# A change to a kernel

A Trainium2 kernel in Tile for eight cores. Each change is traced through the code before it is run; then its result is given, and at the end why.

## The inputs

From the reference program:

~~~python
kernel_name = 'mk_prb_d1_jaxref_r8_197b30'
_drawn_inputs = setup_float32
def setup_float32(seed: int=0):
    np.random.seed(seed)
    _w = jnp.asarray
    def _L0_attn_setup():
        import jax, jax.numpy as jnp
        import numpy as np
        import math
        HIDDEN = 128
        HEADS = 16
        HEAD_DIM = HIDDEN // HEADS
        key = jax.random.key(0)
        ks = jax.random.split(key, 7)
        B, S = (2, 256)
        scale = 1.0 / math.sqrt(HIDDEN)
        return {'x': jax.random.normal(ks[0], (B, S, HIDDEN), dtype=jnp.float32), 'Wq': jax.random.normal(ks[1], (HIDDEN, HIDDEN), dtype=jnp.float32) * scale, 'Wk': jax.random.normal(ks[2], (HIDDEN, HIDDEN), dtype=jnp.float32) * scale, 'Wv': jax.random.normal(ks[3], (HIDDEN, HIDDEN), dtype=jnp.float32) * scale, 'Wo': jax.random.normal(ks[4], (HIDDEN, HIDDEN), dtype=jnp.float32) * scale, 'quantum_phase': jax.random.normal(ks[5], (HEADS, HEAD_DIM), dtype=jnp.float32), 'quantum_amplitude': jnp.ones((HEADS, HEAD_DIM), dtype=jnp.float32)}
    _L0_attn_in = _L0_attn_setup()
    def _L0_ffn_setup():
        import jax, jax.numpy as jnp
        import numpy as np
        TOP_K = 2
        key = jax.random.key(0)
        k1, k2, k3, k4 = jax.random.split(key, 4)
        B, S, H, F, E = (2, 256, 128, 352, 8)
        hidden_states = jax.random.normal(k1, (B, S, H), dtype=jnp.float32)
        wqkv = jax.random.normal(k2, (3 * E, H), dtype=jnp.float32) * 0.02
        w1 = jax.random.normal(k3, (E, 2 * F, H), dtype=jnp.float32) * 0.02
        w2 = jax.random.normal(k4, (E, H, F), dtype=jnp.float32) * 0.02
        return {'hidden_states': hidden_states, 'wqkv': wqkv, 'w1': w1, 'w2': w2}
    _L0_ffn_in = _L0_ffn_setup()
    _d = {'L0_attn_x': _L0_attn_in['x'], 'L0_attn_Wq': _L0_attn_in['Wq'], 'L0_attn_Wk': _L0_attn_in['Wk'], 'L0_attn_Wv': _L0_attn_in['Wv'], 'L0_attn_Wo': _L0_attn_in['Wo'], 'L0_attn_quantum_phase': _L0_attn_in['quantum_phase'], 'L0_attn_quantum_amplitude': _L0_attn_in['quantum_amplitude'], 'L0_ffn_wqkv': _L0_ffn_in['wqkv'], 'L0_ffn_w1': _L0_ffn_in['w1'], 'L0_ffn_w2': _L0_ffn_in['w2']}
    _x0 = _d['L0_attn_x']
    _d['L0_attn_x'] = jax.random.normal(jax.random.fold_in(jax.random.key(0), 1), (1, 2048, 128), dtype=_x0.dtype)
    del _x0
    return _d
def setup_float32(seed=0):
    import zlib
    import numpy as np
    out = dict(_drawn_inputs(seed))
    spreads = {'L0_attn_quantum_amplitude': (1.0, 0.6)}
    factors = {'L0_attn_Wq': 3.564,
     'L0_attn_Wk': 3.18,
     'L0_attn_quantum_phase': 3.175,
     'L0_ffn_wqkv': 8.0,
     'L0_ffn_w1': 8.0,
     'L0_ffn_w2': 8.0}
    for name, (base, spread) in spreads.items():
        noise = np.random.default_rng([zlib.crc32(name.encode()), seed]).standard_normal(out[name].shape)
        drawn = base * np.exp(spread * noise) if base else spread * noise
        out[name] = jnp.asarray(drawn.astype(out[name].dtype))
    for name, factor in factors.items():
        out[name] = (out[name] * factor).astype(out[name].dtype)
    return out
def setup_inputs():
    return {k: jnp.asarray(v).astype(jnp.bfloat16) for k, v in setup_float32(0).items()}
~~~

## The kernel

This version passes the check below.

~~~python
import contextlib
import math
import numpy as np
import ml_dtypes
import concourse.bass as bass
import concourse.tile as tile
from concourse import mybir
F32 = mybir.dt.float32
F16 = mybir.dt.float16
BF = mybir.dt.bfloat16
I32 = mybir.dt.int32
OP = mybir.AluOpType
AF = mybir.ActivationFunctionType
AX = mybir.AxisListType
CORES = ("core_a", "core_b", "hbm")
ALL = [list(range(8))]
S = 2048
T = 16
OFF = 64.0
MS = 64.0
def input_shard_spec():
    return {
        "L0_attn_Wq": (None, CORES),
        "L0_attn_Wk": (None, CORES),
        "L0_attn_Wv": (None, CORES),
        "L0_attn_quantum_phase": (CORES, None),
        "L0_attn_quantum_amplitude": (CORES, None),
        "L0_ffn_w1": (CORES, None, None),
        "L0_ffn_w2": (CORES, None, None),
    }
NB, NP = 8, 8
def bc(ap, axis, n):
    a = ap.unsqueeze(axis)
    shape = list(a.shape)
    shape[axis] = n
    return a.to_broadcast(shape)
def kernel(tc: tile.TileContext, ins: dict, outs: list) -> None:
    nc = tc.nc
    x = ins["L0_attn_x"]
    out = outs[0]
    w1, w2, wqkv = ins["L0_ffn_w1"], ins["L0_ffn_w2"], ins["L0_ffn_wqkv"]
    Wo = ins["L0_attn_Wo"]
    tok = (np.arange(128)[:, None] * T + np.arange(T)[None, :]).astype(np.float64)
    ang = 2 * np.pi * tok / S
    sel_np = np.zeros((128, 18))
    for g in range(4):
        for d in range(9):
            sel_np[32 * g + d, 9 * (g % 2) + d] = 1.0
    tri_np = np.broadcast_to(np.tril(np.ones((8, 8)), -1).reshape(1, 64), (128, 64))
    c32_np = np.concatenate([np.cos(ang), np.sin(ang), np.eye(128), sel_np, tri_np], 1).astype(np.float32)
    sh = np.zeros((128, 128))
    sh[(np.arange(128) + 1) % 128, np.arange(128)] = 1.0
    c16_np = np.concatenate([
        np.eye(128).astype(ml_dtypes.bfloat16).view(np.uint16),
        (np.eye(128) - 1.0 / 128).astype(ml_dtypes.bfloat16).view(np.uint16),
        np.eye(128).astype(np.float16).view(np.uint16),
        sh.astype(np.float16).view(np.uint16)], 1).view(ml_dtypes.bfloat16)
    d32 = nc.inline_tensor(c32_np, name="c_f32")
    d16 = nc.inline_tensor(c16_np, name="c_b16")
    ET = mybir.EngineType
    with contextlib.ExitStack() as es:
        P = es.enter_context(tc.sbuf_pool(name="main", bufs=1))
        WK = es.enter_context(tc.sbuf_pool(name="work", bufs=2))
        PS = es.enter_context(tc.psum_pool(name="psS", bufs=2))
        PA = es.enter_context(tc.psum_pool(name="psA", bufs=1))
        PM = es.enter_context(tc.psum_pool(name="psM", bufs=3))
        es.enter_context(tc.manual_schedule(engines={ET.PE, ET.Activation, ET.DVE, ET.SP}))
        def misc(shape, dt):
            return PM.tile(shape, dt, name="m", tag="m")
        xs = P.tile([128, T + 2, 128], BF, name="xs")
        xv = x.rearrange("o (p t) h -> (o p) t h", t=T)
        ph = P.tile([128, 16], BF, name="ph")
        am = P.tile([128, 16], BF, name="am")
        c16 = P.tile([128, 512], BF, name="c16")
        c32 = P.tile([128, 242], F32, name="c32")
        wn = P.tile([128, 3, 16], BF, name="wn")
        nc.scalar.dma_start(out=ph[:], in_=ins["L0_attn_quantum_phase"].rearrange("h d -> (h d)").partition_broadcast(128))
        nc.scalar.dma_start(out=c16[:], in_=d16[:])
        nc.scalar.dma_start(out=am[:], in_=ins["L0_attn_quantum_amplitude"].rearrange("h d -> (h d)").partition_broadcast(128))
        for q in range(4):
            nc.sync.dma_start(out=xs[:, 4 * q:4 * q + 4, :], in_=xv[:, 4 * q:4 * q + 4, :])
        for i, n in enumerate(("q", "k", "v")):
            nc.gpsimd.dma_start(out=wn[:, i, :], in_=ins["L0_attn_W" + n][:, :])
        pid = nc.sync.partition_id()
        nc.sync.dma_start(out=xs[:, T:T + 2, :], in_=xv[:, bass.ds(pid * 2, 2), :])
        xo = xs[:, T:T + 2, :]
        nc.sync.dma_start(out=c32[:], in_=d32[:])
        w1n = P.tile([88, 8, 128], BF, name="w1n")
        w2n = P.tile([128, 352], BF, name="w2n")
        nc.sync.dma_start(out=w1n[:], in_=w1[0, :, :].rearrange("(c p) h -> p c h", p=88))
        nc.sync.dma_start(out=w2n[:], in_=w2[0, :, :])
        wr = P.tile([24, 128], BF, name="wr")
        nc.sync.dma_start(out=wr[:], in_=wqkv[:, :])
        wo = P.tile([128, 128], BF, name="wo")
        nc.sync.dma_start(out=wo[:], in_=Wo[:, :])
        idb, cmat, idh, shm = c16[:, 0:128], c16[:, 128:256], c16[:, 256:384].bitcast(F16), c16[:, 384:512].bitcast(F16)
        cs = c32[:, 0:32].rearrange("p (a t) -> p a t", a=2)
        idf, sel, tri = c32[:, 32:160], c32[:, 160:178], c32[:, 178:242].rearrange("p (a b) -> p a b", a=8)
        KN = P.tile([128, T, 2, 32], F16, name="KN")
        QN = P.tile([128, T, 2, 2, 32], F16, name="QN")
        V = P.tile([128, T, 2, 32], F16, name="V")
        KS = P.tile([128, 2, 32], F16, name="KS")
        WS = P.tile([128, 1088], BF, name="WS")
        U32 = mybir.dt.uint32
        flat = lambda t: t[:].rearrange("p t h d -> p (t h d)").bitcast(U32)
        nc.vector.memset(flat(KN), 0)
        nc.vector.memset(QN[:].rearrange("p t r h d -> p (t r h d)").bitcast(U32), 0)
        nc.vector.memset(KS[:].rearrange("p h d -> p (h d)").bitcast(U32), 0)
        nc.vector.memset(KN[:, :, :, 0:1], MS)
        nc.gpsimd.memset(flat(V), 0)
        nc.gpsimd.memset(V[:, :, :, 8:9], 1.0)
        nc.gpsimd.memset(WS[96:128, 960:1088], 0.0)
        nc.scalar.preload_act_table(AF.Sin)
        mo = P.tile([128, 4, 16], F32, name="mo")
        RND = 1.5 * 2.0 ** 23
        nc.vector.tensor_scalar(mo[:, 0, :], ph[:], 1.0 / (2 * math.pi), 0.25, OP.mult, OP.add)
        nc.vector.tensor_scalar(mo[:, 1, :], mo[:, 0, :], RND, -RND, OP.add, OP.add)
        nc.vector.tensor_tensor(mo[:, 2, :], mo[:, 0, :], mo[:, 1, :], OP.subtract)
        nc.scalar.activation(mo[:, 3, :], mo[:, 2, :], AF.Sin, scale=6.283185)
        xT = P.tile([128, T, 128], BF, name="xT")
        st = P.tile([128, T + 2, 6], F32, name="st")
        def xq(q, eng):
            pt = misc([128, 4, 128], BF)
            for t in range(4):
                nc.tensor.transpose(pt[:, t, :], xs[:, 4 * q + t, :], idb)
            eng(xT[:, 4 * q:4 * q + 4, :], pt[:])
        def stats(t0, t1):
            for t in range(t0, t1):
                nc.vector.bn_stats(st[:, t, :], xs[:, t, :])
        nc.scalar.preload_act_table(AF.Sqrt)
        xq(0, nc.scalar.copy)
        stats(0, 4)
        xq(1, nc.scalar.copy)
        stats(4, 8)
        mod2 = P.tile([128, 2, 16], F32, name="mod2")
        nc.vector.scalar_tensor_tensor(mod2[:, 0, :], mo[:, 3, :], 8.0 ** -0.25, am[:], OP.mult, OP.mult)
        nc.vector.scalar_tensor_tensor(mod2[:, 1, :], mo[:, 3, :], 2.0 ** -0.5, am[:], OP.mult, OP.mult)
        xq(2, nc.scalar.copy)
        psw = misc([128, 3, 16], F32)
        nc.tensor.matmul(psw[:].rearrange("p a b -> p (a b)"), lhsT=cmat, rhs=wn[:].rearrange("p a b -> p (a b)"), start=True, stop=True)
        wc = P.tile([128, 48], F16, name="wc")
        nc.vector.tensor_tensor(wc[:, 0:32].rearrange("p (a b) -> p a b", a=2), psw[:, 0:2, :], bc(mod2[:, 0, :], 1, 2), OP.mult)
        nc.vector.tensor_tensor(wc[:, 32:48], psw[:, 2, :], mod2[:, 1, :], OP.mult)
        xq(3, nc.scalar.copy)
        stats(8, 18)
        wt = PS.tile([128, 2, 1024], BF, name="wt", tag="s")
        pj = PS.tile([128, T, 64], F32, name="pj", tag="s")
        for t in range(T):
            nc.tensor.matmul(pj[:, t, 0:48], lhsT=xT[:, t, :], rhs=wc[:], start=True, stop=True)
        kq = P.tile([128, T, 16], F32, name="kq")
        nc.scalar.activation(kq[:], pj[:, :, 16:32], AF.Square)
        T2 = T + 2
        va = P.tile([128, 5, T2], F32, name="va")
        nc.vector.tensor_tensor(va[:, 0, :], st[:, :, 1], st[:, :, 4], OP.subtract)
        nc.vector.tensor_tensor(va[:, 1, :], st[:, :, 2], st[:, :, 5], OP.add)
        nc.vector.scalar_tensor_tensor(va[:, 2, :], va[:, 0, :], 0.25, va[:, 0, :], OP.mult, OP.mult)
        nc.vector.tensor_scalar(va[:, 1, :], va[:, 1, :], 1.0 / 128, 1e-5, OP.mult, OP.add)
        nc.vector.tensor_tensor(va[:, 3, :], va[:, 1, :], va[:, 2, :], OP.add)
        nc.vector.reciprocal(va[:, 4, :], va[:, 3, :])
        rs = P.tile([128, T2], F32, name="rs")
        nc.scalar.activation(rs[:], va[:, 4, :], AF.Sqrt)
        nc.scalar.preload_act_table(AF.Exp)
        n2 = P.tile([128, T, 2], F32, name="n2")
        nm = P.tile([128, 2], F32, name="nm")
        oh = P.tile([128, T, 2], F32, name="oh")
        nc.vector.tensor_reduce(n2[:], kq[:].rearrange("p t (h d) -> p t h d", h=2), AX.X, OP.add)
        nc.vector.tensor_tensor(n2[:], n2[:], bc(va[:, 4, 0:T], 2, 2), OP.mult)
        nc.vector.tensor_reduce(nm[:], n2[:].rearrange("p t h -> p h t"), AX.X, OP.max)
        nc.vector.tensor_tensor(oh[:], n2[:], bc(nm[:], 1, T), OP.is_equal)
        ab = P.tile([128, 2, T], F32, name="ab")
        nc.vector.tensor_tensor(ab[:], cs, bc(rs[:, 0:T], 1, 2), OP.mult)
        def rot(dst, c0, t0, n):
            for a in range(2):
                nc.vector.tensor_tensor(dst[:, t0:t0 + n, :, 1 + 8 * a:9 + 8 * a],
                                        pj[:, t0:t0 + n, c0:c0 + 16].rearrange("p t (h d) -> p t h d", h=2),
                                        bc(bc(ab[:, a, t0:t0 + n], 2, 2), 3, 8), OP.mult)
        def qrot(t0, n):
            rot(QN[:, :, 0], 0, t0, n)
            nc.vector.tensor_copy(QN[:, t0:t0 + n, 1], QN[:, t0:t0 + n, 0])
        qrot(0, 2)
        rot(KN, 16, 0, T)
        kp = P.tile([128, T, 2, 16], F16, name="kp")
        nc.vector.tensor_tensor(kp[:], KN[:, :, :, 1:17], bc(oh[:], 3, 16), OP.mult)
        with nc.allow_low_precision(reason="one-hot sum"):
            nc.vector.tensor_reduce(KS[:, :, 1:17], kp[:].rearrange("p t h d -> p h d t"), AX.X, OP.add)
        def qxpose(dst, t0, eng):
            pt = misc([128, 2, 128], F16)
            for t in range(2):
                nc.tensor.transpose(pt[:, t, :], QN[:, t0 + t].rearrange("p r h d -> p (r h d)"), idh)
            eng(dst, pt[:])
        QT1 = {}
        def qt1(b):
            QT1[b] = WK.tile([128, 2, 128], F16, name="qt1", tag="qt1")
            qxpose(QT1[b][:], 2 * b, nc.scalar.copy if b == 0 else nc.vector.tensor_copy)
        qt1(0)
        for c in range(8):
            nc.tensor.transpose(wt[:, 0, 88 * c:88 * c + 88], w1n[:, c, :], idb[0:88, 0:88])
        for c in range(3):
            n = 96 if c == 2 else 128
            nc.tensor.transpose(wt[0:n, 1, 128 * c:128 * c + 128], w2n[:, 128 * c:128 * c + n], idb)
        WA = P.tile([128, 8, 1088], BF, name="WA")
        def share(dst, src, pat="R p f -> S p R f"):
            with tc.collective(replica_groups=ALL, shared_outs=[dst], sems=1) as cc:
                (recv,) = cc.sems
                inc = cc.remote_dma_broadcast_einops(dst, src, remote_sem=recv, repeat=pat)
                cc.wait_inc(recv, inc, acquire=[dst])
        KT = P.tile([128, 8, 128], F16, name="KT")
        for i in range(2):
            pt = misc([128, 4, 128], F16)
            for j in range(4):
                jp = 4 * i + j
                nc.tensor.transpose(pt[:, j, :], KN[:, 2 * jp:2 * jp + 2, :, :].rearrange("p t h d -> p (t h d)"), idh)
            nc.scalar.copy(KT[:, 4 * i:4 * i + 4, :], pt[:])
        nc.scalar.copy(WS[:, 0:704], wt[:, 0, 0:704])
        nc.scalar.copy(WS[:, 704:960], wt[:, 1, 0:256])
        nc.scalar.copy(WS[0:96, 960:1088], wt[0:96, 1, 256:384])
        share(WA[:], WS[:])
        KST = P.tile([128, 2, 128], F16, name="KST")
        nc.gpsimd.memset(KST[:].rearrange("p h c -> p (h c)").bitcast(U32), 0)
        pt = misc([128, 128], F16)
        nc.tensor.transpose(pt[0:64, :], KS[:].rearrange("p h d -> p (h d)"), idh)
        for h in range(2):
            nc.vector.tensor_copy(KST[32 * h:32 * h + 32, h, :], pt[32 * h:32 * h + 32, :])
        q2s = {}
        def submax(b):
            ps = misc([128, 2, 2, 128], F32)
            for t in range(2):
                nc.tensor.matmul(ps[:, t].rearrange("p h c -> p (h c)"), lhsT=QT1[b][:, t, :], rhs=KST[:].rearrange("p h c -> p (h c)"), start=True, stop=True)
            sm = WK.tile([128, 2, 2], F32, name="sm", tag="sm")
            nc.vector.tensor_reduce(sm[:], ps[:], AX.X, OP.max)
            nc.vector.tensor_scalar(QN[:, 2 * b:2 * b + 2, :, :, 0], bc(sm[:], 2, 2), OFF, -1.0 / MS, OP.add, OP.mult)
        def q2make(b):
            q2s[b] = WK.tile([128, 2, 128], F16, name="qt2", tag="qt2")
            qxpose(q2s[b][:], 2 * b, nc.vector.tensor_copy)
        submax(0)
        qrot(2, 14)
        q2make(0)
        vr = P.tile([128, T + 1, 16], F16, name="vr")
        nc.vector.tensor_tensor(vr[:, 0:T, :], pj[:, :, 32:48], bc(rs[:, 0:T], 2, 16), OP.mult)
        def vmake():
            psv = misc([128, 16], F32)
            nc.tensor.matmul(psv[:], lhsT=shm, rhs=vr[:, 0, :], start=True, stop=True)
            nc.vector.tensor_copy(vr[:, T, :], psv[:])
            for h in range(2):
                nc.vector.tensor_tensor(V[:, :, h, 0:8], vr[:, 0:T, 8 * h:8 * h + 8], vr[:, 1:T + 1, 8 * h:8 * h + 8], OP.add)
        xno = P.tile([128, 2, 128], F32, name="xno")
        mo2 = P.tile([128, 2], F32, name="mo2")
        xT32 = P.tile([128, 2, 128], F32, name="xT32")
        xTb = P.tile([128, 256], BF, name="xTb")
        wrT = P.tile([128, 24], F32, name="wrT")
        mx = P.tile([128, 2, 24], F32, name="mx")
        pe = P.tile([128, 2, 8, 8], F32, name="pe")
        pm = P.tile([128, 2, 8], F32, name="pm")
        den = P.tile([128, 2, 8], F32, name="den")
        lg = P.tile([128, 2, 8], F32, name="lg")
        rk = P.tile([128, 2, 8, 8], F32, name="rk")
        rq = P.tile([128, 2, 8, 8], F32, name="rq")
        mk = P.tile([128, 2, 8], F32, name="mk")
        top = P.tile([128, 2], F32, name="top")
        cden = P.tile([128, 2], F32, name="cden")
        cw = P.tile([128, 2, 8], F32, name="cw")
        def own_xn():
            nc.vector.tensor_tensor(mo2[:], st[:, T:T2, 1], st[:, T:T2, 4], OP.add)
            nc.vector.tensor_scalar(mo2[:], mo2[:], 0.5, None, OP.mult)
            for t in range(2):
                nc.vector.tensor_scalar(xno[:, t, :], xo[:, t, :], mo2[:, t:t + 1], rs[:, T + t:T + t + 1], OP.subtract, OP.mult)
        def own_xT():
            pt = misc([128, 2, 128], F32)
            for t in range(2):
                nc.tensor.transpose(pt[:, t, :], xno[:, t, :], idf)
            nc.vector.tensor_copy(xT32[:], pt[:])
            nc.vector.tensor_copy(xTb[:], xT32[:].rearrange("p t c -> p (t c)"))
            pt = misc([128, 24], BF)
            nc.tensor.transpose(pt[:], wr[:], idb[0:24, 0:24])
            nc.vector.tensor_copy(wrT[:], pt[:])
        def router1():
            pr = misc([128, 2, 24], F32)
            for t in range(2):
                nc.tensor.matmul(pr[:, t, :], lhsT=xT32[:, t, :], rhs=wrT[:], start=True, stop=True)
            nc.vector.tensor_copy(mx[:], pr[:])
            nc.vector.tensor_tensor(pe[:], bc(mx[:, :, 0:8], 3, 8), bc(mx[:, :, 8:16], 2, 8), OP.mult)
            nc.vector.tensor_reduce(pm[:], pe[:], AX.X, OP.max)
            nc.vector.tensor_tensor(pe[:], pe[:], bc(pm[:], 3, 8), OP.subtract)
        def router2():
            nc.scalar.activation(pe[:], pe[:], AF.Exp)
        def router3():
            nc.vector.tensor_reduce(den[:], pe[:], AX.X, OP.add)
            nc.vector.reciprocal(den[:], den[:])
            nc.vector.tensor_tensor(pe[:], pe[:], bc(den[:], 3, 8), OP.mult)
            nc.vector.tensor_tensor(pe[:], pe[:], bc(mx[:, :, 16:24], 2, 8), OP.mult)
            nc.vector.tensor_reduce(lg[:], pe[:], AX.X, OP.add)
            nc.vector.tensor_tensor(rk[:], bc(lg[:], 2, 8), bc(lg[:], 3, 8), OP.is_equal)
            nc.vector.tensor_tensor(rk[:], rk[:], bc(tri, 1, 2), OP.mult)
            nc.vector.tensor_tensor(rq[:], bc(lg[:], 2, 8), bc(lg[:], 3, 8), OP.is_gt)
            nc.vector.tensor_tensor(rk[:], rk[:], rq[:], OP.add)
            nc.vector.tensor_reduce(mk[:], rk[:], AX.X, OP.add)
            nc.vector.tensor_scalar(mk[:], mk[:], 2.0, None, OP.is_lt)
            nc.vector.tensor_reduce(top[:], lg[:], AX.X, OP.max)
            nc.vector.tensor_tensor(lg[:], lg[:], bc(top[:], 2, 8), OP.subtract)
        def router4():
            nc.scalar.activation(lg[:], lg[:], AF.Exp)
        def router5():
            nc.vector.tensor_tensor(lg[:], lg[:], mk[:], OP.mult)
            nc.vector.tensor_reduce(cden[:], lg[:], AX.X, OP.add)
            nc.vector.reciprocal(cden[:], cden[:])
            nc.vector.scalar_tensor_tensor(cw[:], lg[:], 0.5, bc(cden[:], 2, 8), OP.mult, OP.mult)
        base = P.tile([128, T, 128], BF, name="base")
        evy = P.tile([128, 8, 2, 128], BF, name="evy")
        ysend = P.tile([128, 2, 128], BF, name="ysend")
        yacc = P.tile([128, 2, 128], F32, name="yacc")
        F = {}
        def h1(dst, e, off, n):
            nc.tensor.matmul(dst, lhsT=WA[:, e, off:off + n], rhs=xTb[:], start=True, stop=True)
        def f_pe1a(e):
            pa = misc([128, 2, 256], F32)
            for c in range(2):
                h1(pa[:, c, :], e, 128 * c, 128)
            F[e] = dict(pa=pa)
        def f_pe1b(e):
            p2 = misc([128, 2, 256], F32)
            h1(p2[0:96, 0, :], e, 256, 96)
            h1(p2[0:96, 1, :], e, 608, 96)
            F[e]["p2"] = p2
        def f_act1(e):
            f = F[e]
            f["th"] = WK.tile([128, 3, 256], F32, name="th", tag="th")
            nc.scalar.activation(f["th"][:, 0:2, :], f["pa"][:], AF.Tanh, scale=0.5)
        def f_act2(e):
            f = F[e]
            nc.scalar.activation(f["th"][0:96, 2, :], f["p2"][0:96, 0, :], AF.Tanh, scale=0.5)
        def f_dve1a(e):
            f = F[e]
            f["u"] = WK.tile([128, 3, 256], F32, name="u", tag="u")
            f["he"] = WK.tile([128, 3, 256], BF, name="he", tag="he")
            nc.vector.scalar_tensor_tensor(f["u"][:, 0:2, :], f["th"][:, 0:2, :], 1.0, f["pa"][:], OP.add, OP.mult)
        def f_dve1b(e):
            f = F[e]
            u, th, p2 = f["u"], f["th"], f["p2"]
            nc.vector.scalar_tensor_tensor(u[0:96, 2, :], th[0:96, 2, :], 1.0, p2[0:96, 0, :], OP.add, OP.mult)
            nc.vector.tensor_tensor(f["he"][0:96, 2, :], u[0:96, 2, :], p2[0:96, 1, :], OP.mult)
        def f_pe2(e):
            pg = misc([128, 2, 256], F32)
            for c in range(2):
                h1(pg[:, c, :], e, 352 + 128 * c, 128)
            F[e]["pg"] = pg
        def f_dve2(e):
            f = F[e]
            nc.vector.tensor_tensor(f["he"][:, 0:2, :], f["u"][:, 0:2, :], f["pg"][:], OP.mult)
        def f_pe3(e):
            he = F[e]["he"]
            py = misc([128, 2, 128], F32)
            for t in range(2):
                for c in range(3):
                    n = 96 if c == 2 else 128
                    nc.tensor.matmul(py[:, t, :], lhsT=he[0:n, c, 128 * t:128 * t + 128], rhs=WA[0:n, e, 704 + 128 * c:832 + 128 * c], start=(c == 0), stop=(c == 2))
            F[e]["py"] = py
        def f_dve3(e):
            py = F[e]["py"]
            for t in range(2):
                if e == 0:
                    nc.vector.tensor_scalar(yacc[:, t, :], py[:, t, :], cw[:, t, e:e + 1], None, OP.mult)
                else:
                    dst = ysend if e == 7 else yacc
                    nc.vector.scalar_tensor_tensor(dst[:, t, :], py[:, t, :], cw[:, t, e:e + 1], yacc[:, t, :], OP.mult, OP.add)
        def ffn_share():
            share(evy[:].rearrange("p r t c -> p r (t c)"), ysend[:].rearrange("p t c -> p (t c)"))
            nc.gpsimd.tensor_tensor(base[:], evy[:].rearrange("p r t c -> p (r t) c"), xs[:, 0:T, :], OP.add)
        NS = NB * NP
        pts, o = {}, {}
        acc = PA.tile([128, 2, 256], F32, name="acc")
        def scores(i):
            b, k, par = i // NP, i % NP // 2, i % 2
            sc = PS.tile([128, 2, 2, 256], F32, name="sc", tag="s")
            for jj in range(2):
                for h in range(2):
                    g = 2 * par + h
                    nc.tensor.matmul(sc[:, h, jj, :], lhsT=KT[32 * g:32 * g + 32, 2 * k + jj, :], rhs=q2s[b][32 * g:32 * g + 32].rearrange("p t c -> p (t c)"), start=True, stop=True)
            return sc
        def expo(i, sc):
            pt = WK.tile([128, 2, 2, 256], BF, name="pt", tag="pt", bufs=6)
            nc.scalar.activation(pt[:], sc[:], AF.Exp)
            pts[i] = pt
        def pv2(i):
            b, k = i // NP, i % NP // 2
            for jj in range(2):
                for par in range(2):
                    for h in range(2):
                        g = 2 * par + h
                        nc.tensor.matmul(acc[32 * g:32 * g + 32, b % 2, :], lhsT=V[:, 2 * (2 * k + jj) + par, h, :], rhs=pts[i + par][:, h, jj, :], start=(k + jj == 0), stop=(k == NP // 2 - 1 and jj == 1))
        def fin1(b):
            oT = WK.tile([128, 256], F32, name="oT", tag="oT")
            nc.vector.tensor_copy(oT[:], acc[:, b % 2, :])
            o[b] = [oT]
        def fin2(b):
            oT = o[b][0]
            nat = misc([128, 2, 2, 9], F32)
            for t in range(2):
                nc.tensor.matmul(nat[:, t].rearrange("p h d -> p (h d)"), lhsT=oT[:, 128 * t:128 * t + 128], rhs=sel, start=True, stop=True)
            rl = WK.tile([128, 2, 2], F32, name="rl", tag="rl")
            nc.vector.reciprocal(rl[:], nat[:, :, :, 8])
            on = WK.tile([128, 2, 2, 8], F16, name="on", tag="on")
            nc.vector.tensor_tensor(on[:], nat[:, :, :, 0:8], bc(rl[:], 3, 8), OP.mult)
            o[b].append(on)
        def fin3(b):
            on = o[b][1]
            po = misc([16, 2, 128], F16)
            for t in range(2):
                nc.tensor.transpose(po[:, t, :], on[:, t].rearrange("p h d -> p (h d)"), idh)
            osend = WK.tile([16, 256], F16, name="osend", tag="osend")
            nc.vector.tensor_copy(osend[:], po[:].rearrange("p t c -> p (t c)"))
            ev = P.tile([128, 256], F16, name=f"ev{b}")
            share(ev[:], osend[:], "R p f -> S (R p) f")
            o[b].append(ev)
        def fin4(b):
            ev = o[b][2]
            pf = misc([128, 2, 128], F32)
            for t in range(2):
                nc.tensor.matmul(pf[:, t, :], lhsT=ev[:, 128 * t:128 * t + 128], rhs=wo[:], start=True, stop=True)
            ot = WK.tile([128, 2, 128], BF, name="ot", tag="ot")
            nc.vector.tensor_tensor(ot[:], pf[:], base[:, 2 * b:2 * b + 2, :], OP.add)
            nc.sync.dma_start(out=out.rearrange("o (p t) h -> (o p) t h", t=T)[:, 2 * b:2 * b + 2, :], in_=ot[:])
        C = {i: [] for i in range(NS + 8)}
        A = {i: [] for i in range(NS + 8)}
        M = {i: [] for i in range(NS + 8)}
        def at(d, i, f, *a):
            d[i].append((f, a))
        for b in range(1, NB):
            i = NP * (b - 1)
            at(M, i + 1, qt1, b)
            at(M, i + 3, submax, b)
            at(M, i + 5, q2make, b)
        at(A, 0, vmake)
        at(A, 1, own_xn)
        at(M, 3, own_xT)
        at(M, 5, router1)
        at(A, 7, router2)
        at(A, 7, router3)
        at(A, 9, router4)
        at(A, 9, router5)
        seq = [(f_pe1a, 0), (f_pe1b, 0), (f_pe2, 0)]
        for e in range(1, 8):
            seq += [(f_pe1a, e), (f_pe3, e - 1), (f_pe1b, e), (f_pe2, e)]
        seq += [None, (f_pe3, 7)]
        P0, NPR = 6, 18
        for k, it in enumerate(seq):
            if it is None:
                continue
            f, e = it
            i = 2 * (P0 + k * NPR // len(seq)) + 1
            at(M, i, f, e)
            for g in {f_pe1a: [f_act1, f_dve1a], f_pe1b: [f_act2, f_dve1b], f_pe2: [f_dve2], f_pe3: [f_dve3]}[f]:
                at(A, i + 1, g, e)
        yl = 2 * (P0 + (len(seq) - 1) * NPR // len(seq)) + 2
        at(A, yl, ffn_share)
        for b in range(NB - 1):
            at(M, NP * b + 9, fin1, b)
            at(M, NP * b + 11, fin2, b)
            at(M, NP * b + 13, fin3, b)
        for b in range(6):
            at(M, yl + 11 + 2 * b, fin4, b)
        def run(d, i):
            for f, a in d.get(i, []):
                f(*a)
        for i in range(NS):
            sc = scores(i)
            run(C, i)
            expo(i, sc)
            run(A, i)
            if i % 2:
                if i >= 3:
                    pv2(i - 3)
                run(M, i)
        pv2(NS - 2)
        fin1(7)
        fin2(7)
        fin3(7)
        for i in range(NS, NS + 8):
            run(A, i)
            run(M, i)
        fin4(6)
        fin4(7)
~~~

## The check

Each version is built for the chip and then run in the instruction-level simulator with its race detector on. The run must end, and the outputs must be finite and agree with the reference within bounds. A version can fail by a data race, a semaphore race, a deadlock, NaN or inf, wrong values, a read of memory that it has not written, or a refusal by the build. The simulator fills memory that was never written with NaN and refuses most reads of bytes that still belong to an earlier tile. Tile gives a tile its slot at its first write; tiles of one tag take their slots in the order in which the code first writes them, while other ready work may be reordered; a deadlock over slots is found when the kernel is built.

## Change 1, to the kernel above

~~~diff
--- before.py
+++ after.py
@@ -57,33 +57,35 @@
         sh.astype(np.float16).view(np.uint16)], 1).view(ml_dtypes.bfloat16)
     d32 = nc.inline_tensor(c32_np, name="c_f32")
     d16 = nc.inline_tensor(c16_np, name="c_b16")
+    dsel = nc.inline_tensor(np.eye(T, dtype=np.float32), name="c_own")
     ET = mybir.EngineType
     with contextlib.ExitStack() as es:
         P = es.enter_context(tc.sbuf_pool(name="main", bufs=1))
         WK = es.enter_context(tc.sbuf_pool(name="work", bufs=2))
         PS = es.enter_context(tc.psum_pool(name="psS", bufs=2))
         PA = es.enter_context(tc.psum_pool(name="psA", bufs=1))
-        PM = es.enter_context(tc.psum_pool(name="psM", bufs=3))
+        PM = es.enter_context(tc.psum_pool(name="psM", bufs=1))
+        PF = es.enter_context(tc.psum_pool(name="psF", bufs=2))
         es.enter_context(tc.manual_schedule(engines={ET.PE, ET.Activation, ET.DVE, ET.SP}))
         def misc(shape, dt):
             return PM.tile(shape, dt, name="m", tag="m")
-        xs = P.tile([128, T + 2, 128], BF, name="xs")
+        def fbank(shape, dt):
+            return PF.tile(shape, dt, name="f", tag="f")
+        xs = P.tile([128, T, 128], BF, name="xs")
         xv = x.rearrange("o (p t) h -> (o p) t h", t=T)
         ph = P.tile([128, 16], BF, name="ph")
         am = P.tile([128, 16], BF, name="am")
         c16 = P.tile([128, 512], BF, name="c16")
         c32 = P.tile([128, 242], F32, name="c32")
         wn = P.tile([128, 3, 16], BF, name="wn")
+        nc.scalar.dma_start(out=c16[:], in_=d16[:])
         nc.scalar.dma_start(out=ph[:], in_=ins["L0_attn_quantum_phase"].rearrange("h d -> (h d)").partition_broadcast(128))
-        nc.scalar.dma_start(out=c16[:], in_=d16[:])
-        nc.scalar.dma_start(out=am[:], in_=ins["L0_attn_quantum_amplitude"].rearrange("h d -> (h d)").partition_broadcast(128))
+        nc.scalar.preload_act_table(AF.Sin)
         for q in range(4):
             nc.sync.dma_start(out=xs[:, 4 * q:4 * q + 4, :], in_=xv[:, 4 * q:4 * q + 4, :])
         for i, n in enumerate(("q", "k", "v")):
             nc.gpsimd.dma_start(out=wn[:, i, :], in_=ins["L0_attn_W" + n][:, :])
-        pid = nc.sync.partition_id()
-        nc.sync.dma_start(out=xs[:, T:T + 2, :], in_=xv[:, bass.ds(pid * 2, 2), :])
-        xo = xs[:, T:T + 2, :]
+        nc.scalar.dma_start(out=am[:], in_=ins["L0_attn_quantum_amplitude"].rearrange("h d -> (h d)").partition_broadcast(128))
         nc.sync.dma_start(out=c32[:], in_=d32[:])
         w1n = P.tile([88, 8, 128], BF, name="w1n")
         w2n = P.tile([128, 352], BF, name="w2n")
@@ -93,6 +95,11 @@
         nc.sync.dma_start(out=wr[:], in_=wqkv[:, :])
         wo = P.tile([128, 128], BF, name="wo")
         nc.sync.dma_start(out=wo[:], in_=Wo[:, :])
+        pid = nc.sync.partition_id()
+        xo = P.tile([128, 2, 128], BF, name="xo")
+        nc.sync.dma_start(out=xo[:], in_=xv[:, bass.ds(pid * 2, 2), :])
+        own = P.tile([128, 2, T], F32, name="own")
+        nc.sync.dma_start(out=own[:], in_=dsel[bass.ds(pid * 2, 2), :].partition_broadcast(128))
         idb, cmat, idh, shm = c16[:, 0:128], c16[:, 128:256], c16[:, 256:384].bitcast(F16), c16[:, 384:512].bitcast(F16)
         cs = c32[:, 0:32].rearrange("p (a t) -> p a t", a=2)
         idf, sel, tri = c32[:, 32:160], c32[:, 160:178], c32[:, 178:242].rearrange("p (a b) -> p a b", a=8)
@@ -110,7 +117,6 @@
         nc.gpsimd.memset(flat(V), 0)
         nc.gpsimd.memset(V[:, :, :, 8:9], 1.0)
         nc.gpsimd.memset(WS[96:128, 960:1088], 0.0)
-        nc.scalar.preload_act_table(AF.Sin)
         mo = P.tile([128, 4, 16], F32, name="mo")
         RND = 1.5 * 2.0 ** 23
         nc.vector.tensor_scalar(mo[:, 0, :], ph[:], 1.0 / (2 * math.pi), 0.25, OP.mult, OP.add)
@@ -118,71 +124,80 @@
         nc.vector.tensor_tensor(mo[:, 2, :], mo[:, 0, :], mo[:, 1, :], OP.subtract)
         nc.scalar.activation(mo[:, 3, :], mo[:, 2, :], AF.Sin, scale=6.283185)
         xT = P.tile([128, T, 128], BF, name="xT")
-        st = P.tile([128, T + 2, 6], F32, name="st")
-        def xq(q, eng):
-            pt = misc([128, 4, 128], BF)
+        st = P.tile([128, T, 6], F32, name="st")
+        def xq(q):
+            pt = fbank([128, 4, 128], BF)
             for t in range(4):
                 nc.tensor.transpose(pt[:, t, :], xs[:, 4 * q + t, :], idb)
-            eng(xT[:, 4 * q:4 * q + 4, :], pt[:])
+            nc.scalar.copy(xT[:, 4 * q:4 * q + 4, :], pt[:])
         def stats(t0, t1):
             for t in range(t0, t1):
                 nc.vector.bn_stats(st[:, t, :], xs[:, t, :])
-        nc.scalar.preload_act_table(AF.Sqrt)
-        xq(0, nc.scalar.copy)
+        xq(0)
+        xq(1)
         stats(0, 4)
-        xq(1, nc.scalar.copy)
-        stats(4, 8)
         mod2 = P.tile([128, 2, 16], F32, name="mod2")
-        nc.vector.scalar_tensor_tensor(mod2[:, 0, :], mo[:, 3, :], 8.0 ** -0.25, am[:], OP.mult, OP.mult)
-        nc.vector.scalar_tensor_tensor(mod2[:, 1, :], mo[:, 3, :], 2.0 ** -0.5, am[:], OP.mult, OP.mult)
-        xq(2, nc.scalar.copy)
+        nc.gpsimd.tensor_tensor(mod2[:, 0, :], mo[:, 3, :], am[:], OP.mult)
+        nc.gpsimd.tensor_scalar(mod2[:, 1, :], mod2[:, 0, :], 2.0 ** -0.5, None, OP.mult)
+        nc.gpsimd.tensor_scalar(mod2[:, 0, :], mod2[:, 0, :], 8.0 ** -0.25, None, OP.mult)
+        stats(4, 10)
+        xq(2)
         psw = misc([128, 3, 16], F32)
         nc.tensor.matmul(psw[:].rearrange("p a b -> p (a b)"), lhsT=cmat, rhs=wn[:].rearrange("p a b -> p (a b)"), start=True, stop=True)
         wc = P.tile([128, 48], F16, name="wc")
         nc.vector.tensor_tensor(wc[:, 0:32].rearrange("p (a b) -> p a b", a=2), psw[:, 0:2, :], bc(mod2[:, 0, :], 1, 2), OP.mult)
         nc.vector.tensor_tensor(wc[:, 32:48], psw[:, 2, :], mod2[:, 1, :], OP.mult)
-        xq(3, nc.scalar.copy)
-        stats(8, 18)
+        xq(3)
+        stats(10, 16)
+        nc.scalar.preload_act_table(AF.Sqrt)
         wt = PS.tile([128, 2, 1024], BF, name="wt", tag="s")
         pj = PS.tile([128, T, 64], F32, name="pj", tag="s")
         for t in range(T):
             nc.tensor.matmul(pj[:, t, 0:48], lhsT=xT[:, t, :], rhs=wc[:], start=True, stop=True)
         kq = P.tile([128, T, 16], F32, name="kq")
         nc.scalar.activation(kq[:], pj[:, :, 16:32], AF.Square)
-        T2 = T + 2
-        va = P.tile([128, 5, T2], F32, name="va")
+        for c in range(8):
+            nc.tensor.transpose(wt[:, 0, 88 * c:88 * c + 88], w1n[:, c, :], idb[0:88, 0:88])
+        for c in range(3):
+            n = 96 if c == 2 else 128
+            nc.tensor.transpose(wt[0:n, 1, 128 * c:128 * c + 128], w2n[:, 128 * c:128 * c + n], idb)
+        va = P.tile([128, 5, T], F32, name="va")
         nc.vector.tensor_tensor(va[:, 0, :], st[:, :, 1], st[:, :, 4], OP.subtract)
         nc.vector.tensor_tensor(va[:, 1, :], st[:, :, 2], st[:, :, 5], OP.add)
         nc.vector.scalar_tensor_tensor(va[:, 2, :], va[:, 0, :], 0.25, va[:, 0, :], OP.mult, OP.mult)
         nc.vector.tensor_scalar(va[:, 1, :], va[:, 1, :], 1.0 / 128, 1e-5, OP.mult, OP.add)
         nc.vector.tensor_tensor(va[:, 3, :], va[:, 1, :], va[:, 2, :], OP.add)
         nc.vector.reciprocal(va[:, 4, :], va[:, 3, :])
-        rs = P.tile([128, T2], F32, name="rs")
+        rs = P.tile([128, T], F32, name="rs")
         nc.scalar.activation(rs[:], va[:, 4, :], AF.Sqrt)
         nc.scalar.preload_act_table(AF.Exp)
         n2 = P.tile([128, T, 2], F32, name="n2")
         nm = P.tile([128, 2], F32, name="nm")
         oh = P.tile([128, T, 2], F32, name="oh")
         nc.vector.tensor_reduce(n2[:], kq[:].rearrange("p t (h d) -> p t h d", h=2), AX.X, OP.add)
-        nc.vector.tensor_tensor(n2[:], n2[:], bc(va[:, 4, 0:T], 2, 2), OP.mult)
+        nc.vector.tensor_tensor(n2[:], n2[:], bc(va[:, 4, :], 2, 2), OP.mult)
         nc.vector.tensor_reduce(nm[:], n2[:].rearrange("p t h -> p h t"), AX.X, OP.max)
         nc.vector.tensor_tensor(oh[:], n2[:], bc(nm[:], 1, T), OP.is_equal)
         ab = P.tile([128, 2, T], F32, name="ab")
-        nc.vector.tensor_tensor(ab[:], cs, bc(rs[:, 0:T], 1, 2), OP.mult)
+        nc.vector.tensor_tensor(ab[:], cs, bc(rs[:], 1, 2), OP.mult)
         def rot(dst, c0, t0, n):
             for a in range(2):
                 nc.vector.tensor_tensor(dst[:, t0:t0 + n, :, 1 + 8 * a:9 + 8 * a],
                                         pj[:, t0:t0 + n, c0:c0 + 16].rearrange("p t (h d) -> p t h d", h=2),
                                         bc(bc(ab[:, a, t0:t0 + n], 2, 2), 3, 8), OP.mult)
-        def qrot(t0, n):
-            rot(QN[:, :, 0], 0, t0, n)
+        rot(QN[:, :, 0], 0, 0, 2)
+        ks = P.tile([128, T, 2, 8], F32, name="ks")
+        kr = P.tile([128, 2, 8], F32, name="kr")
+        oa = P.tile([128, 2, 2, T], F32, name="oa")
+        ar = P.tile([128, 2, 2], F32, name="ar")
+        cn = P.tile([128, 2], F32, name="cn")
+        nc.vector.tensor_tensor(ks[:], pj[:, :, 16:32].rearrange("p t (h d) -> p t h d", h=2), bc(oh[:], 3, 8), OP.mult)
+        nc.vector.tensor_tensor(oa[:], bc(ab[:], 1, 2), bc(oh[:].rearrange("p t h -> p h t"), 2, 2), OP.mult)
+        nc.vector.tensor_reduce(kr[:], ks[:].rearrange("p t h d -> p h d t"), AX.X, OP.add)
+        nc.vector.tensor_reduce(ar[:], oa[:], AX.X, OP.add)
+        nc.vector.tensor_tensor(KS[:, :, 1:17].rearrange("p h (a d) -> p h a d", a=2), bc(kr[:], 2, 2), bc(ar[:], 3, 8), OP.mult)
+        def qrep(t0, n):
             nc.vector.tensor_copy(QN[:, t0:t0 + n, 1], QN[:, t0:t0 + n, 0])
-        qrot(0, 2)
-        rot(KN, 16, 0, T)
-        kp = P.tile([128, T, 2, 16], F16, name="kp")
-        nc.vector.tensor_tensor(kp[:], KN[:, :, :, 1:17], bc(oh[:], 3, 16), OP.mult)
-        with nc.allow_low_precision(reason="one-hot sum"):
-            nc.vector.tensor_reduce(KS[:, :, 1:17], kp[:].rearrange("p t h d -> p h d t"), AX.X, OP.add)
         def qxpose(dst, t0, eng):
             pt = misc([128, 2, 128], F16)
             for t in range(2):
@@ -193,34 +208,27 @@
             QT1[b] = WK.tile([128, 2, 128], F16, name="qt1", tag="qt1")
             qxpose(QT1[b][:], 2 * b, nc.scalar.copy if b == 0 else nc.vector.tensor_copy)
         qt1(0)
-        for c in range(8):
-            nc.tensor.transpose(wt[:, 0, 88 * c:88 * c + 88], w1n[:, c, :], idb[0:88, 0:88])
-        for c in range(3):
-            n = 96 if c == 2 else 128
-            nc.tensor.transpose(wt[0:n, 1, 128 * c:128 * c + 128], w2n[:, 128 * c:128 * c + n], idb)
         WA = P.tile([128, 8, 1088], BF, name="WA")
         def share(dst, src, pat="R p f -> S p R f"):
             with tc.collective(replica_groups=ALL, shared_outs=[dst], sems=1) as cc:
                 (recv,) = cc.sems
                 inc = cc.remote_dma_broadcast_einops(dst, src, remote_sem=recv, repeat=pat)
                 cc.wait_inc(recv, inc, acquire=[dst])
-        KT = P.tile([128, 8, 128], F16, name="KT")
-        for i in range(2):
-            pt = misc([128, 4, 128], F16)
-            for j in range(4):
-                jp = 4 * i + j
-                nc.tensor.transpose(pt[:, j, :], KN[:, 2 * jp:2 * jp + 2, :, :].rearrange("p t h d -> p (t h d)"), idh)
-            nc.scalar.copy(KT[:, 4 * i:4 * i + 4, :], pt[:])
-        nc.scalar.copy(WS[:, 0:704], wt[:, 0, 0:704])
-        nc.scalar.copy(WS[:, 704:960], wt[:, 1, 0:256])
-        nc.scalar.copy(WS[0:96, 960:1088], wt[0:96, 1, 256:384])
-        share(WA[:], WS[:])
         KST = P.tile([128, 2, 128], F16, name="KST")
         nc.gpsimd.memset(KST[:].rearrange("p h c -> p (h c)").bitcast(U32), 0)
         pt = misc([128, 128], F16)
         nc.tensor.transpose(pt[0:64, :], KS[:].rearrange("p h d -> p (h d)"), idh)
         for h in range(2):
             nc.vector.tensor_copy(KST[32 * h:32 * h + 32, h, :], pt[32 * h:32 * h + 32, :])
+        rot(KN, 16, 0, T)
+        nc.scalar.copy(WS[:, 0:704], wt[:, 0, 0:704])
+        KT = P.tile([128, 8, 128], F16, name="KT")
+        def ktmake(i):
+            pt = fbank([128, 4, 128], F16)
+            for j in range(4):
+                jp = 4 * i + j
+                nc.tensor.transpose(pt[:, j, :], KN[:, 2 * jp:2 * jp + 2, :, :].rearrange("p t h d -> p (t h d)"), idh)
+            nc.scalar.copy(KT[:, 4 * i:4 * i + 4, :], pt[:])
         q2s = {}
         def submax(b):
             ps = misc([128, 2, 2, 128], F32)
@@ -233,10 +241,17 @@
             q2s[b] = WK.tile([128, 2, 128], F16, name="qt2", tag="qt2")
             qxpose(q2s[b][:], 2 * b, nc.vector.tensor_copy)
         submax(0)
-        qrot(2, 14)
+        ktmake(0)
+        ktmake(1)
+        nc.scalar.copy(WS[:, 704:960], wt[:, 1, 0:256])
+        nc.scalar.copy(WS[0:96, 960:1088], wt[0:96, 1, 256:384])
+        share(WA[:], WS[:])
+        qrep(0, 2)
         q2make(0)
+        rot(QN[:, :, 0], 0, 2, 14)
+        qrep(2, 14)
         vr = P.tile([128, T + 1, 16], F16, name="vr")
-        nc.vector.tensor_tensor(vr[:, 0:T, :], pj[:, :, 32:48], bc(rs[:, 0:T], 2, 16), OP.mult)
+        nc.vector.tensor_tensor(vr[:, 0:T, :], pj[:, :, 32:48], bc(rs[:], 2, 16), OP.mult)
         def vmake():
             psv = misc([128, 16], F32)
             nc.tensor.matmul(psv[:], lhsT=shm, rhs=vr[:, 0, :], start=True, stop=True)
@@ -259,11 +274,17 @@
         top = P.tile([128, 2], F32, name="top")
         cden = P.tile([128, 2], F32, name="cden")
         cw = P.tile([128, 2, 8], F32, name="cw")
+        sw = P.tile([128, 2, 2, T], F32, name="sw")
+        ro = P.tile([128, 2, 2], F32, name="ro")
         def own_xn():
-            nc.vector.tensor_tensor(mo2[:], st[:, T:T2, 1], st[:, T:T2, 4], OP.add)
-            nc.vector.tensor_scalar(mo2[:], mo2[:], 0.5, None, OP.mult)
-            for t in range(2):
-                nc.vector.tensor_scalar(xno[:, t, :], xo[:, t, :], mo2[:, t:t + 1], rs[:, T + t:T + t + 1], OP.subtract, OP.mult)
+            nc.vector.tensor_tensor(sw[:, 0], own[:], bc(st[:, :, 1], 1, 2), OP.mult)
+            nc.vector.tensor_tensor(sw[:, 1], own[:], bc(st[:, :, 4], 1, 2), OP.mult)
+            nc.vector.tensor_tensor(sw[:, 0], sw[:, 0], sw[:, 1], OP.add)
+            nc.vector.tensor_tensor(sw[:, 1], own[:], bc(rs[:], 1, 2), OP.mult)
+            nc.vector.tensor_reduce(ro[:], sw[:], AX.X, OP.add)
+            nc.vector.tensor_scalar(mo2[:], ro[:, 0, :], 0.5, None, OP.mult)
+            for t in range(2):
+                nc.vector.tensor_scalar(xno[:, t, :], xo[:, t, :], mo2[:, t:t + 1], ro[:, 1, t:t + 1], OP.subtract, OP.mult)
         def own_xT():
             pt = misc([128, 2, 128], F32)
             for t in range(2):
@@ -304,7 +325,6 @@
             nc.vector.tensor_reduce(cden[:], lg[:], AX.X, OP.add)
             nc.vector.reciprocal(cden[:], cden[:])
             nc.vector.scalar_tensor_tensor(cw[:], lg[:], 0.5, bc(cden[:], 2, 8), OP.mult, OP.mult)
-        base = P.tile([128, T, 128], BF, name="base")
         evy = P.tile([128, 8, 2, 128], BF, name="evy")
         ysend = P.tile([128, 2, 128], BF, name="ysend")
         yacc = P.tile([128, 2, 128], F32, name="yacc")
@@ -312,12 +332,12 @@
         def h1(dst, e, off, n):
             nc.tensor.matmul(dst, lhsT=WA[:, e, off:off + n], rhs=xTb[:], start=True, stop=True)
         def f_pe1a(e):
-            pa = misc([128, 2, 256], F32)
+            pa = fbank([128, 2, 256], F32)
             for c in range(2):
                 h1(pa[:, c, :], e, 128 * c, 128)
             F[e] = dict(pa=pa)
         def f_pe1b(e):
-            p2 = misc([128, 2, 256], F32)
+            p2 = fbank([128, 2, 256], F32)
             h1(p2[0:96, 0, :], e, 256, 96)
             h1(p2[0:96, 1, :], e, 608, 96)
             F[e]["p2"] = p2
@@ -339,7 +359,7 @@
             nc.vector.scalar_tensor_tensor(u[0:96, 2, :], th[0:96, 2, :], 1.0, p2[0:96, 0, :], OP.add, OP.mult)
             nc.vector.tensor_tensor(f["he"][0:96, 2, :], u[0:96, 2, :], p2[0:96, 1, :], OP.mult)
         def f_pe2(e):
-            pg = misc([128, 2, 256], F32)
+            pg = fbank([128, 2, 256], F32)
             for c in range(2):
                 h1(pg[:, c, :], e, 352 + 128 * c, 128)
             F[e]["pg"] = pg
@@ -357,14 +377,11 @@
         def f_dve3(e):
             py = F[e]["py"]
             for t in range(2):
-                if e == 0:
-                    nc.vector.tensor_scalar(yacc[:, t, :], py[:, t, :], cw[:, t, e:e + 1], None, OP.mult)
-                else:
-                    dst = ysend if e == 7 else yacc
-                    nc.vector.scalar_tensor_tensor(dst[:, t, :], py[:, t, :], cw[:, t, e:e + 1], yacc[:, t, :], OP.mult, OP.add)
+                dst = ysend if e == 7 else yacc
+                src = xo if e == 0 else yacc
+                nc.vector.scalar_tensor_tensor(dst[:, t, :], py[:, t, :], cw[:, t, e:e + 1], src[:, t, :], OP.mult, OP.add)
         def ffn_share():
             share(evy[:].rearrange("p r t c -> p r (t c)"), ysend[:].rearrange("p t c -> p (t c)"))
-            nc.gpsimd.tensor_tensor(base[:], evy[:].rearrange("p r t c -> p (r t) c"), xs[:, 0:T, :], OP.add)
         NS = NB * NP
         pts, o = {}, {}
         acc = PA.tile([128, 2, 256], F32, name="acc")
@@ -397,7 +414,10 @@
             for t in range(2):
                 nc.tensor.matmul(nat[:, t].rearrange("p h d -> p (h d)"), lhsT=oT[:, 128 * t:128 * t + 128], rhs=sel, start=True, stop=True)
             rl = WK.tile([128, 2, 2], F32, name="rl", tag="rl")
+            lz = WK.tile([128, 2, 2], F32, name="lz", tag="lz")
             nc.vector.reciprocal(rl[:], nat[:, :, :, 8])
+            nc.vector.tensor_scalar(lz[:], nat[:, :, :, 8], 0.0, 2.0 ** -28, OP.mult, OP.add)
+            nc.vector.scalar_tensor_tensor(rl[:], rl[:], 2.0 ** 28, lz[:], OP.mult, OP.mult)
             on = WK.tile([128, 2, 2, 8], F16, name="on", tag="on")
             nc.vector.tensor_tensor(on[:], nat[:, :, :, 0:8], bc(rl[:], 3, 8), OP.mult)
             o[b].append(on)
@@ -417,7 +437,7 @@
             for t in range(2):
                 nc.tensor.matmul(pf[:, t, :], lhsT=ev[:, 128 * t:128 * t + 128], rhs=wo[:], start=True, stop=True)
             ot = WK.tile([128, 2, 128], BF, name="ot", tag="ot")
-            nc.vector.tensor_tensor(ot[:], pf[:], base[:, 2 * b:2 * b + 2, :], OP.add)
+            nc.vector.tensor_tensor(ot[:], pf[:], evy[:, b], OP.add)
             nc.sync.dma_start(out=out.rearrange("o (p t) h -> (o p) t h", t=T)[:, 2 * b:2 * b + 2, :], in_=ot[:])
         C = {i: [] for i in range(NS + 8)}
         A = {i: [] for i in range(NS + 8)}
@@ -437,27 +457,26 @@
         at(A, 7, router3)
         at(A, 9, router4)
         at(A, 9, router5)
-        seq = [(f_pe1a, 0), (f_pe1b, 0), (f_pe2, 0)]
-        for e in range(1, 8):
-            seq += [(f_pe1a, e), (f_pe3, e - 1), (f_pe1b, e), (f_pe2, e)]
-        seq += [None, (f_pe3, 7)]
-        P0, NPR = 6, 18
-        for k, it in enumerate(seq):
-            if it is None:
-                continue
-            f, e = it
-            i = 2 * (P0 + k * NPR // len(seq)) + 1
-            at(M, i, f, e)
-            for g in {f_pe1a: [f_act1, f_dve1a], f_pe1b: [f_act2, f_dve1b], f_pe2: [f_dve2], f_pe3: [f_dve3]}[f]:
-                at(A, i + 1, g, e)
-        yl = 2 * (P0 + (len(seq) - 1) * NPR // len(seq)) + 2
-        at(A, yl, ffn_share)
+        P0 = 5
+        for e in range(8):
+            i = 2 * (P0 + 3 * e) + 1
+            at(M, i, f_pe1a, e)
+            at(A, i + 1, f_act1, e)
+            at(A, i + 2, f_dve1a, e)
+            at(M, i + 2, f_pe1b, e)
+            at(A, i + 3, f_act2, e)
+            at(A, i + 4, f_dve1b, e)
+            at(M, i + 4, f_pe2, e)
+            at(A, i + 5, f_dve2, e)
+            at(M, i + (8 if e < 7 else 6), f_pe3, e)
+            at(M, i + (8 if e < 7 else 6), f_dve3, e)
+        at(A, 2 * (P0 + 21) + 8, ffn_share)
         for b in range(NB - 1):
-            at(M, NP * b + 9, fin1, b)
+            M[NP * b + 9].insert(0, (fin1, (b,)))
             at(M, NP * b + 11, fin2, b)
             at(M, NP * b + 13, fin3, b)
         for b in range(6):
-            at(M, yl + 11 + 2 * b, fin4, b)
+            at(M, NS, fin4, b)
         def run(d, i):
             for f, a in d.get(i, []):
                 f(*a)
~~~

### Trace

1. Hunks in order.
- Constants and pools: `dsel` is a 16x16 identity in DRAM. `PM` drops from 3 bufs to 1, and `PF` (tag "f") gets 2.
- Loads: `xs` shrinks to T columns. `xo` and `own` become tiles of their own, and the ACT and SP DMAs move.
- Setup: `st`, `va` and `rs` shrink to T. `xq` uses `fbank`. `mod2` moves to GpSimd, and the `wt` transposes and the Sqrt preload move.
- `KS` is built from `ks`, `oa`, `kr` and `ar`. `cn` is unused. `qrot` splits into `rot` and `qrep`.
- `ktmake` goes to tag "f", and the `WS` copies are split and moved.
- `own_xn` selects with `own`, `sw` and `ro`.
- FFN: pa, p2 and pg use tag "f". The residual enters through `yacc`, and `base` goes.
- `fin2` adds `lz`, and `fin4` adds `evy[:, b]`.
- The FFN timetable is rewritten, `fin1` goes first in its list, and `fin4` of blocks 0–5 moves to 64.

2. PSUM space. Tag "s" holds 2 tiles of 4096 bytes (`pj`: 16*64*4; `wt`: 2*1024*2; `sc`: 4*256*4), so 4 banks. `acc` is 1 bank, tag "m" 1 (largest `ps`, 512 fp32), tag "f" 2 (`pa`, 512 fp32). The total is 8, which the Trainium skill gives as the number of banks per partition. It fits exactly.

3. Can the single "m" slot deadlock? PE, ACT, DVE and SP follow program order, so it cannot if each "m" tile has its last reader placed before the next one's first write.
- Setup: `psw` is read by both `wc` products before `xq(3)`. `qt1(0)` ends in its copy, the `KS` transpose in two KST copies, `submax(0)` in its reduce, and `q2make(0)` in its copy.
- Loop: `psv`, both tiles of `own_xT`, `pr`, `nat`, `po` and `pf` are consumed inside their functions.
- `py` was the danger, since its reader used to run an iteration later. Now `at(M, ..., f_pe3, e)` is followed at the same index by `f_dve3`, so it is drained before any later "m" tile.

4. Tag "f", two slots. For e=0, i=11: pa at M 11, act1 at A 12, dve1a at A 13, p2 at M 13, act2 at A 14, dve1b at A 15, pg at M 15, dve2 at A 16, next pa at M 17. `run(A,i)` precedes `run(M,i)`, so pa is drained before p2 is written. For e=4, i=35, the pattern is the same. For e=7, i=53: pg at 57, dve2 at 58, pe3 and dve3 at 59, share at A 60. Every M index is odd, so none is skipped, and 64 is run by the tail loop. No wait points backwards.

5. Tag "s". `pj` is last read by the `vr` product and `wt` by the `WS` copies, all ahead of `scores(0)`. Moving the `wt` transposes earlier only fills the second slot sooner.

6. FFN work tiles. `he` of e is written at A i+4 and i+5 and read by pe3 at M i+8; `he` of e+2 is written from i+16. `th` and `u` end by i+5. `cw` is finished at A 9 and first used at M 19. Two slots suffice.

7. `xo` and `own`: are they written before use? Both are SP DMAs ahead of `own_xn`, and Tile orders reads after them. `dsel[bass.ds(pid * 2, 2), :]` takes rows 2·pid and 2·pid+1; pid=7 gives 14 and 15, inside 16. The broadcast shape is [128,2,16], matching `own`. How the builder lowers a runtime slice of an inline tensor is not printed; `xv` uses the same kind of slice on an input.

8. `own_xn` values. `sw[:, 0]` becomes own*(mean even + mean odd). `sw[:, 1]` is first a temporary, read by the add, then own*rs. The reduce gives `ro` [128,2,2]; half of row 0 is the mean and row 1 is rs. A one-hot sum adds only zeros, so the former values are reproduced.

9. `mod2` on GpSimd: products of SBUF tiles only, so the PSUM ban is not touched. The order is raw, then raw·2^-0.5 into index 1, then index 0 scaled by 8^-0.25. Would the in-place scale overtake the read? The skill says consecutive Pool instructions are no barrier between cores; here each reads its own partitions, and Tile tracks the tile's read and write. The products match the old ones.

10. `KS`. ks is [128,T,2,8], with one PSUM input. oa is [128,h,a,T] from ab [new,a,T] and oh [h,new,T]. kr is [128,h,d] and ar is [128,h,a]. Their product lands at 1+8a+d, exactly `rot`'s layout. The reductions write fp32, so dropping `allow_low_precision` exposes nothing; the fp16 write is an elementwise product. A tie of two fp32 norms would square the double count, but drawn data make that remote.

11. `qt1(0)` now runs before `qrep(0, 2)`, so is the r=1 half unwritten? It is zero: `nc.vector.memset(QN[...], 0)`. Its transposed rows 64–127 meet KST rows 64–127, also memset to zero, so the scores do not change. `submax(0)` writes column 0 for both r, then `qrep(0, 2)` copies r=0 over r=1, then `q2make(0)` reads. For block 1, `qrep(2, 14)` precedes the loop. `ktmake` follows `rot(KN, 16, 0, T)`. The order closes.

12. `fin2`: can rl·2^28 overflow? The offset is 64 and sm is a score of a real key, so the true maximum is at least sm up to fp16 rounding. The sum is at least near e^-64 = 1.6e-28, rl at most about 6.2e27, and times 2.7e8 gives 1.7e36, below 3.4e38. Then `lz` = 2^-28 restores rl exactly. Overflow would need the sum below 7.9e-31, more than 5 in the exponent away; the rounding of (sm+64)/64, times 64, is hundredths.

13. Residual. For e=0 src is `xo`, so ysend = x + FFN on the owner's columns 2r and 2r+1. `evy[:, b]` holds rank b, the columns of block b, so x is added once. Rounding to bf16 happened in `base` before as well.

14. `fin1(b)` comes first at M 8b+9. At i=9, `pv2(6)` has just closed block 0; `pv2(8)` comes at i=11 on the other half of `acc`. For b=6, i=57 runs `pv2(54)`, that block's last. `fin4(0..5)` at 64 follow `ffn_share` at 60 and their ev shares; evy's `acquire` covers the read.

15. Leftovers: no use of `T2`, `qrot`, `kp` or `base` remains. `cn` is allocated and never touched, and no printed line shows a refusal of that. SBUF loses the 4 KiB `base` and gains about 2 KiB of small tiles.

16. Weighing: no fault was found. The riskiest places are the single "m" slot, closed by pairing `f_dve3` with `f_pe3`, and the 2^28 scaling, closed by the bound from the real key. What remains open is the builder's treatment of the sliced inline tensor and of the unused tile. The forecast is a pass.

Verdict before the run: it passes the check (chance of passing: 83 in 100).

### Result

The version passed the check.

## Why change 1 passed

A near version deadlocked:

~~~text
concourse.bass_interp.DeadlockException: Deadlock detected!
Tile m_713 (needed by I-714, InstMatmult from kernel.py::415) is waiting for a slot of tag 'm' (without tag= or offset=, a tile's tag is its name) of pool 'psM' (bufs=1); all of that tag's slots are held by m_703.
If the tiles on a line above must be live at the same time, raise bufs= for their tag or give some of them another tag.
Core 0, ins I-715, InstMatmult from kernel.py::415 deadlocked waiting for instruction I-714, InstMatmult from kernel.py::415 to start in instruction I-715
[cut]
~~~

From that version to this one:

~~~diff
--- before.py
+++ after.py
@@ -470,5 +470,5 @@
             at(A, i + 5, f_dve2, e)
             at(M, i + (8 if e < 7 else 6), f_pe3, e)
-            at(A, i + (9 if e < 7 else 7), f_dve3, e)
+            at(M, i + (8 if e < 7 else 6), f_dve3, e)
         at(A, 2 * (P0 + 21) + 8, ffn_share)
         for b in range(NB - 1):
~~~

The tightest place is pool `psM`, cut from `bufs=3` to `bufs=1`. With one slot, each "m" tile must be read out before the next one's first write, and the manually scheduled engines, PE and DVE among them, keep program order.

`f_pe3` writes `py`, and `f_dve3` is its only reader. The near version put that reader at `at(A, i + (9 if e < 7 else 7), f_dve3, e)`, one index after `f_pe3`. For e=0, `f_pe3` runs at M 19, and `fin2` of block 1 (8·1+11=19) follows in the same list. Its `nat` matmul needs the slot `py` holds. DVE has `fin2`'s `nc.vector.reciprocal(rl[:], nat[:, :, :, 8])` ahead of `f_dve3`, which alone frees the slot. That is a cycle.

The message names m_713 waiting for the one slot of 'm', held by m_703. `kernel.py::415` is the `nat` matmul by the header `+414` of change 1's `fin2` hunk. The message names neither `py` nor the block, but both follow from the code: `py` is the only "m" tile of the near version whose reader is placed after a later "m" tile's first write, and M 19 is the first index where that happens.

The passing version lists `f_dve3` directly after `f_pe3` at the same M index, so `py` is drained before any later "m" tile. The kernel before change 1 read `py` an index later too, but had three slots. The rule comes from the message and the stated slot rule.

On a chip. No chip run of this version is shown, and a pass in the simulator leaves that open.

The trace in hindsight. Step 3 decided it: it named `py` as the danger, "since its reader used to run an iteration later", and closed it with the pairing of `f_pe3` and `f_dve3` at one index. The near version's run bears this out. It did not name the tile that would collide, `nat` of `fin2` at M 19.

The "match" in step 9 holds only up to fp32 rounding: the old code multiplied by the constant before `am`, the new code after it.

The pass settles the doubts left in steps 7 and 15: the builder takes `dsel[bass.ds(pid * 2, 2), :]` on an inline tensor, and the untouched `cn` is not refused. Step 10's dismissal of a tie and step 12's size of the fp16 rounding rested on the drawn data, which no printed line tabulates; the pass shows only that neither pushed this run out of bounds, and other inputs were not run.

To carry over. When a change cuts a pool to one slot, list for each of its tiles the index of the write and of the last read. Look for any other tile of that tag first written between them by engines that keep program order.
